# A change to a kernel

A Trainium2 kernel in raw Bass. Each change is traced through the code before it is run; then its result is given, and at the end why.

## The inputs

From the reference program:

~~~python
kernel_name = 'mk_adaln_d1_jaxref_r8_506a92'
~~~

The reference program's inputs, by name, type and shape:

~~~text
L0_attn_x: float32 [4, 512, 128]
L0_attn_wq: float32 [128, 1024]
L0_attn_wk: float32 [128, 256]
L0_attn_wv: float32 [128, 256]
L0_attn_wr: float32 [128, 64]
L0_attn_wo: float32 [1024, 128]
L0_ffn_w_router: float32 [128, 8]
L0_ffn_w_up: float32 [7, 128, 512]
L0_ffn_w_gate: float32 [7, 128, 512]
L0_ffn_w_down: float32 [7, 512, 128]
L0_ffn_ws_up: float32 [128, 512]
L0_ffn_ws_gate: float32 [128, 512]
L0_ffn_ws_down: float32 [512, 128]
L0_c: float32 [4, 128]
L0_wmod: float32 [128, 768]
~~~

## The kernel

This version passes the check below. Parts that the changes do not touch are left out, as marked.

~~~python
from contextlib import ExitStack
import concourse.bass as bass
from concourse import mybir
import numpy as np
F32 = mybir.dt.float32
F16 = mybir.dt.float16
U32 = mybir.dt.uint32
ALU = mybir.AluOpType
ACT = mybir.ActivationFunctionType
AX_X = mybir.AxisListType.X
P = 128
B, T, DIM = 4, 512, 128
H, KV, HD, NODES = 16, 4, 64, 4
TB = T // P
NT = B * TB
NH = B * H
STEPS = NH * TB
HALF = HD // 2
SPAN = 8
PAIRS = H // 2
GROUP = H // KV
E, HID = 8, 512
SORTED = (B * T + (E - 1) * (P - 1)) // P
ROW = DIM + 2
TOKENS = B * T
UNITS, PIECES, PIECE = E, 6, 256
LAST = (B - 1) * TB
BIG = 32768.0
MAGIC = 12582912.0
TURN = 2.0 ** 14
TURN_ALL = float(np.float32(TURN / (2 * np.pi)))
TURN_HIGH = 2607.0
TURN_LOW = float(np.float32(TURN / (2 * np.pi) - TURN_HIGH))
TWO_PI = float(np.float32(2 * np.pi))
EPS = 1e-5
def block_kernel(nc, x, wq, wk, wv, wr, wo, w_router, w_up, w_gate, w_down, ws_up, ws_gate, ws_down,
                 c, wmod, inv_freq, out):
    ctx = ExitStack()
    with ctx:
        def sb(name, shape, dt=F32):
            return ctx.enter_context(nc.sbuf_tensor(name, shape, dt))
        def sem(name):
            return ctx.enter_context(nc.semaphore(name))
        ctx.enter_context(nc.allow_non_contiguous_dma(reason="small transposed loads"))
        psum = ctx.enter_context(nc.psum_tensor("psum", [P, 8, 512], F32))
        bank = [psum[:, i, :] for i in range(8)]
# ... lines 47 to 50 left out
        identbig = sb("identbig", [P, P], F16)
        causal = sb("causal", [P, T], F16)
        before = sb("before", [P, P], F16)
# ... lines 54 to 83 left out
        NS = NT * H
# ... lines 85 to 92 left out
        RED = int(np.sum(_rotary_frequencies()[0] * (T - 1) >= 3.14))
        COLS = 2 * SPAN
        posT = sb("posT", [P, TOKENS], F16)
        PIECED = 3 * 2 * COLS
# ... lines 97 to 103 left out
        R = [sb(f"R{u}", [P, TB, 2, 3, HD]) for u in range(2)]
# ... lines 105 to 108 left out
        QK = sb("QK", [P, 2, 3, T])
        QK_flat = QK[:, :, :, :].rearrange("p u j t -> p (u j t)")
        mk = sb("mk", [P, B, 3, T], F16)
        RING = 2
        mring = sb("mring", [P, RING, 3, T], F16)
        probs = sb("probs", [P, 7, T])
        expA, expB = probs[:, 0:3, :], probs[:, 3:7, :]
        negmax = [sb(f"negmax{g}", [P, 2]) for g in range(4)]
        den = [sb(f"den{g}", [P, 2]) for g in range(4)]
        rden = [sb(f"rden{g}", [P, 2]) for g in range(4)]
        coef = [sb(f"coef{g}", [P, 2]) for g in range(4)]
# ... lines 120 to 151 left out
        halves_d = nc.dram_tensor("weight_halves", [UNITS, P, 2, 3, HID], F16, kind="Internal").ap()
        xs_d = nc.dram_tensor("sorted_rows", [SORTED * P + TOKENS, ROW], F32, kind="Internal").ap()
        yt_d = nc.dram_tensor("expert_rows", [TOKENS + SORTED * P, DIM], F32, kind="Internal").ap()
        w_sh = R[0][:, :, :, :, :].rearrange("p t e j d -> p (t e j d)").bitcast(F16).rearrange(
            "p (l k n) -> p l k n", l=2, k=3)
        AHEAD, UPS, DNS = 4, 3, 4
# ... lines 158 to 182 left out
        passed = red_flat[:, 168:168 + SORTED * (E - 1)].rearrange("p (t e) -> p t e", e=E - 1)
        rbuf = sb("rbuf", [P, 4 * NT * E])
        rl = rbuf[:, 0:NT * E].rearrange("p (t e) -> p t e", e=E)
        rr = rbuf[:, NT * E:4 * NT * E].rearrange("p (k t e) -> p k t e", k=3, e=E)
        rm = sb("rm", [P, 4, NT])
        one16 = sb("one16", [P, NT + 1, E], F16)
        def halves_of(b):
            where = rbuf[:, 0:T] if b == 0 else hT[:, (b - 1) * T:b * T]
            return where.bitcast(F16).rearrange("p (l t) -> p l t", l=2)
        names = """c_in wr_in loaded x_in0 x_in1 x_in2 x_in3 out_done const_done ident_done
            mm_in0 mm_in1 c_exp c_step mod_mm mod_raw mod_sign mod_mag mod_done
            gcol_done ga_mm ga_ev hs_hi hs_lo bn_s bn_a var_e std_dev rs_step xn_done xn_a xn_t h_ready zeros_done big_done
            lg_mm lg_ev rank_s rank_m w_tanh l_mem mem16 sel_a sel_b sel_cp code_p code_e gap_done
            codes_done pos_mm pr_pos row_mm row_ev mk_t mk_ev w_step w_done
            turn_step ang_mm ang_abs trig_done qk_mm prod_done add_done q_done kd_done
            k2_done kt_done k_done t_done t_ev v_mm v_ev scores_done negmax_done exp_done rden_done coef_done
            wa_done acc_done pt_done pt_ev pv_done y_ev wo_mm att_done x1_done
            r_mm r_ev r_step r_sub r_exp r_norm r_one r_pick rank_mm place_step
            place_done ids_step ids_done c_row h2_copy h2_low h0_copy h0_low
            hr_t hr_ev tok_done sent gc_done gb_mm gb_ev zero_set zero_done w_in w_hi w_lo w_out sh_in
            wt0 wt1 wt2 wt3 ud_in up_mm up_in dn_in
            sg0 sg1 sg2 sg3 sg4 sg5 xt_mm xt_hi xt_lo gu_mm silu_done hid_done hid_hi hid_lo down_mm sh_mul sh_add
            y_row y_out0 y_out1 y_out2 y_out3 back0 back1 back2 back3 b_mul fin_done""".split()
        S = {n: sem(n) for n in names}
        def places(k):
            n, s = k // TB, k % TB
            i = 6 * n + (0, 1, 2, 4)[s]
            return [(i + j) % 4 for j in range(1 if s < 2 else 2)]
        last_use, before_use = {}, []
        for k in range(STEPS):
            before_use.append(max([last_use[i] for i in places(k) if i in last_use], default=None))
            for i in places(k):
                last_use[i] = k
        def score_area(k, e):
            b_, w = places(k), (k % TB + 1) * P
            return bank[b_[0]][:, e * w:(e + 1) * w] if len(b_) == 1 else bank[b_[e]][:, 0:w]
        def score_pair(k):
            b_, w = places(k), (k % TB + 1) * P
            if len(b_) == 1:
                return bank[b_[0]][:, 0:2 * w].rearrange("p (e t) -> p e t", e=2)
            return psum[:, b_[0]:b_[0] + 2, 0:w]
        def angle_tile(k):
            n, s = k // TB, k % TB
            if s == 1 and n % SPAN < TB and n // SPAN + 1 < NH // SPAN:
                return n // SPAN * TB + n % SPAN
            return None
        turns = [("t", 0), ("t", 1)]
        for k in range(STEPS + 2 * TB):
            if k + 2 < STEPS:
                turns.append(("t", k + 2))
            if 0 <= k - 4 < STEPS:
                turns.append(("pt", k - 4))
            if angle_tile(k) is not None:
                turns.append(("a", angle_tile(k)))
        turn_of = {what: i for i, what in enumerate(turns)}
        def turn_bank(what):
            return bank[4 + turn_of[what] % 3]
        def wait_turn(eng, what):
            i = turn_of[what] - 3
            if i >= 0:
                kind, number = turns[i]
                eng.wait_ge(S[{"t": "t_ev", "pt": "pt_ev", "a": "ang_abs"}[kind]], TB + 2 * number + 2 if kind == "a" else number + 1)
        block = ctx.enter_context(nc.Block())
        def piece(m, q):
            k, half = q // 2, q % 2
            if k < 2:
                src = (ws_up, ws_gate)[k] if m == 0 else (w_up, w_gate)[k][m - 1]
                src = src[:, half * PIECE:(half + 1) * PIECE]
            else:
                src = (ws_down if m == 0 else w_down[m - 1])[half * PIECE:(half + 1) * PIECE, :].rearrange(
                    "(c p) n -> p c n", p=P)
            return src, halves_d[m, :, :, k, half * PIECE:(half + 1) * PIECE]
        @block.sync
        def _(sp):
            sp.dma_start(c_t[:, :], c.rearrange("b d -> d b")).then_inc(S["c_in"], 16)
            sp.dma_start(w_mod[:, :], wmod).then_inc(S["c_in"], 16)
            sp.dma_start(freq[:, :], inv_freq).then_inc(S["c_in"], 16)
# ... lines 260 to 275 left out
            def load_piece(i):
                src = piece(i // PIECES, i % PIECES)[0]
                dst = wst[:, :] if i % PIECES < 4 else wst[:, :].rearrange("p (c n) -> p c n", c=2)
                sp.dma_start(dst, src).then_inc(S["w_in"], 16)
            def keep_piece(i):
                sp.wait_ge(S["w_lo"], i + 1)
                sp.dma_start(piece(i // PIECES, i % PIECES)[1], whl[:, :, :]).then_inc(S["w_out"], 16)
            sp.wait_ge(S["mk_ev"], 6)
            sp.wait_ge(S["zeros_done"], 2 * RING + 1)
            for n in range(NH):
                b, h, r = n // H, n % H, n % RING
                if n >= RING:
                    sp.wait_ge(S["scores_done"], 2 * TB * (n - RING + 1))
                sp.dma_start(mring[0:NODES, r, :, :], mk[h * NODES:(h + 1) * NODES, b, :, :]).then_inc(S[f"mm_in{r}"], 16)
                i = n - RING
                if 0 <= i - 1 < UNITS * PIECES:
# ... lines 292 to 303 left out
            def tile_weights(j):
                e = sp.value_load(ids_u[0:1, j:j + 1], min_val=0, max_val=E - 2)
                sp.dma_start(w_gate_t[:, j % AHEAD, :, :],
                             halves_d[1:E, :, :, 1, :][bass.ds(e, 1)].rearrange("a p l n -> p (a l) n")
                             ).then_inc(S[f"wt{j % AHEAD}"], 16)
# ... lines 309 to 329 left out
        def _(pool):
            pool.memset(zero[:, :], 0.0).then_inc(S["const_done"], 1)
            pool.wait_ge(S["const_done"], 1)
            pool.affine_select(out=big_row[:, :], in_=zero[:, :], compare_op=ALU.not_equal, fill=BIG, base=-32,
                               pattern=[[-1, 1]], channel_multiplier=1).then_inc(S["big_done"], 1)
            for t_, v in ((one_half, 0.5), (ident, 0.0), (ident16, 0.0), (identbig, 0.0), (causal, 0.0), (before, 1.0),
                          (ones16, 1.0), (half_pi, float(np.pi / 2))):
                pool.memset(t_[:, :], v).then_inc(S["const_done"], 1)
            pool.iota(rank8[:, :], [[-1, E]], base=E, channel_multiplier=0,
                      allow_small_or_imprecise_dtypes=True).then_inc(S["const_done"], 1)
            pool.wait_ge(S["const_done"], 10)
            for t_, v in ((ident, 1.0), (ident16, 1.0), (identbig, BIG)):
                pool.affine_select(out=t_[:, :], in_=t_[:, :], compare_op=ALU.not_equal, fill=v, base=0,
                                   pattern=[[-1, P]], channel_multiplier=1).then_inc(S["ident_done"], 1)
            pool.affine_select(out=causal[:, :], in_=causal[:, :], compare_op=ALU.is_ge, fill=-BIG, base=T - P,
                               pattern=[[-1, T]], channel_multiplier=1).then_inc(S["ident_done"], 1)
            pool.affine_select(out=before[:, :], in_=before[:, :], compare_op=ALU.is_gt, fill=0.0, base=0,
# ... lines 347 to 353 left out
            pool.iota(tile_no[:, :], [[1, SORTED]], base=0, channel_multiplier=0,
                      allow_small_or_imprecise_dtypes=True).then_inc(S["const_done"], 1)
            pool.wait_ge(S["const_done"], 17)
            pool.wait_ge(S["zeros_done"], 2 * RING + 1)
# ... lines 358 to 364 left out
            def split_rows(i, high, low, src):
                pool.tensor_copy(high, src).then_inc(S["hs_hi"], 1)
                pool.wait_ge(S["hs_hi"], i + 1)
                pool.tensor_tensor(low, src, high, ALU.subtract).then_inc(S["hs_lo"], 1)
# ... lines 369 to 384 left out
                def over_slot(t_):
                    return t_.unsqueeze(2).to_broadcast([P, TB, HD])
# ... lines 387 to 391 left out
                        def halves(t_, a):
                            return t_.rearrange("p t e (j a f) -> p (t e) j a f", j=2, a=2)[:, :, :, a, :]
# ... lines 394 to 414 left out
            def coefficients(k):
                n, s = k // TB, k % TB
                a = (n // H * TB + s) * H + n % H
                pool.wait_ge(S["rden_done"], k + 1)
                pool.tensor_tensor(coef[k % 4][:, :], rden[k % 4][:, :], wslot[:, a, :], ALU.mult
                                   ).then_inc(S["coef_done"], 1)
# ... lines 421 to 426 left out
            def split(i):
                pool.wait_ge(S["w_in"], 16 * (i + 1))
                if i >= 1:
                    pool.wait_ge(S["w_out"], 16 * i)
                pool.tensor_copy(whl[:, 0, :], wst[:, :]).then_inc(S["w_hi"], 1)
                pool.wait_ge(S["w_hi"], i + 1)
                pool.tensor_tensor(whl[:, 1, :], wst[:, :], whl[:, 0, :], ALU.subtract).then_inc(S["w_lo"], 1)
# ... lines 434 to 465 left out
            def up_weights(j):
                e = pool.value_load(ids_u[0:1, j:j + 1], min_val=0, max_val=E - 2)
                if j >= UPS:
                    pool.wait_ge(S["up_mm"], 16 + j - UPS + 1)
                pool.tensor_copy(w_up_t32[:, j % UPS, :, :], w_ud32[:, bass.ds(e, 1), :, 0, :].rearrange("p a l n -> p (a l) n")
                                ).then_inc(S["up_in"], 1)
            def send_row(j):
                pool.wait_ge(S["y_row"], j + 1)
                pool.indirect_dma_start(
                    yt_d[:, :], bass.IndirectOffsetOnAxis(ap=xrows[:, j, DIM + 1:DIM + 2].bitcast(U32), axis=0),
                    yrows[j % 4], None).then_inc(S[f"y_out{j % 4}"], 16)
# ... lines 477 to 487 left out
        def _(act):
            def mask_rows(r):
                for kinds, sign in ((slice(0, 1), 1.0), (slice(1, 3), -1.0)):
                    t_ = mring[:, r, kinds, :]
                    act.activation(t_, big_row[:, :].unsqueeze(2).to_broadcast([P, t_.shape[1], T]), ACT.Copy, scale=sign
                                   ).then_inc(S["zeros_done"], 1)
            act.wait_ge(S["const_done"], 1)
# ... lines 495 to 497 left out
            act.wait_ge(S["c_in"], 48)
            act.activation(c_e[:, :], c_t[:, :], ACT.Exp, scale=-1.0).then_inc(S["c_exp"], 1)
            act.preload_act_table(ACT.Sqrt)
            act.activation(zero_rows[:, :, :], zero[:, :].unsqueeze(2).to_broadcast([P, SORTED, ROW]), ACT.Copy
                           ).then_inc(S["zeros_done"], 1)
            def deviations(turn, t0, t1):
                act.wait_ge(S["var_e"], turn + 1)
                act.activation(sd[:, t0:t1], ve[:, t0:t1], ACT.Sqrt).then_inc(S["std_dev"], 1)
            def modulate(turn, b, src):
                which, dst = (0, hT) if turn == 0 else (3, h2T)
                act.wait_ge(S["xn_t"], turn * B + b + 1)
                act.activation(dst[:, b * T:(b + 1) * T], src, ACT.Identity,
                               bias=mod[:, which, b:b + 1], scale=mod[:, which + 1, b:b + 1]
                               ).then_inc(S["h_ready"], 1)
            deviations(0, 0, NT)
            act.preload_act_table(ACT.Exp)
            act.wait_ge(S["rs_step"], 5)
            for t_ in range(NT):
                if t_ % TB >= 2:
                    act.activation(xn[:, t_, :], x1[:, t_, :], ACT.Identity, bias=rs[:, 2, t_:t_ + 1],
                                   scale=rs[:, 1, t_:t_ + 1]).then_inc(S["xn_a"], 1)
            act.wait_ge(S["mod_done"], 3)
            for b in range(B):
# ... lines 521 to 527 left out
            def keep_value(g):
                act.wait_ge(S["v_mm"], g + 1)
                act.activation(v_b[:, g % 3, :, :].rearrange("p t d -> p (t d)"), psM[:, 0:TB * HD], ACT.Copy
                               ).then_inc(S["v_ev"], 1)
            keep_value(0)
            def keep_mask(i):
                kind, half = i // 2, i % 2
                act.wait_ge(S["mk_t"], i + 1)
                act.activation(mk[0:HD, half * 2:half * 2 + 2, kind, :],
                               bank16[(0, 1, 2, 3, 6, 0)[i]][0:HD, :].rearrange("p (b t) -> p b t", b=2), ACT.Copy,
                               scale=BIG).then_inc(S["mk_ev"], 1)
            def keep_positions(b):
                act.wait_ge(S["row_mm"], b + 1)
                act.activation(posT[0:PIECED, b * T:(b + 1) * T], bank[(4, 4, 6, 0)[b]][0:PIECED, :], ACT.Copy, scale=1.0 / TURN
                               ).then_inc(S["row_ev"], 1)
            def trigonometry(j):
                sine, cosine = [trig[:, j % 2, i, :, :, :, :].rearrange("p h t s f -> p (h t s f)") for i in range(2)]
                act.wait_ge(S["ang_abs"], TB * (2 * j + 1))
                if j:
                    act.activation(sine, sine, ACT.Sin, scale=-TWO_PI).then_inc(S["trig_done"], 1)
                act.activation(cosine, cosine, ACT.Sin, scale=-TWO_PI, bias=half_pi[:, 0:1]).then_inc(S["trig_done"], 1)
            for i in range(4):
                keep_mask(i)
# ... lines 551 to 553 left out
            for t_ in range(TB):
                act.wait_ge(S["ang_abs"], t_ + 1)
                act.activation(trig[:, 0, 0, :, t_, :, :].rearrange("p h s f -> p h (s f)"),
                               bank[(5, 1, 2, 3)[t_]][:, :].rearrange("p (h c) -> p h c", h=SPAN), ACT.Sin, scale=-TWO_PI
                               ).then_inc(S["trig_done"], 1)
            for b in range(1, B):
                keep_positions(b)
            trigonometry(0)
            act.wait_ge(S["w_step"], 3)
            act.activation(lmax[:, 0, :], lmax[:, 0, :], ACT.Tanh, scale=0.5).then_inc(S["w_tanh"], 1)
            act.wait_ge(S["w_tanh"], 1)
            for e in range(2):
                act.activation(wslot[:, :, e], lmax[:, 0, :], ACT.Identity, scale=0.5 - e, bias=one_half[:, 0:1]
                               ).then_inc(S["w_done"], 1)
            act.preload_act_table(ACT.Exp)
            def keep_qk(i):
                n, tb = i // TB, i % TB
                act.wait_ge(S["t_done"], i + 1)
                act.activation(QK[:, n % 2, :, tb * P:(tb + 1) * P], turn_bank(("t", i))[:, 0:3 * P].rearrange("p (j t) -> p j t", j=3),
                               ACT.Copy, scale=HD ** -0.25).then_inc(S["t_ev"], 1)
            def move_pt(k):
                n, ib = k // TB, k % TB
                w = ib + 1
                act.wait_ge(S["pt_done"], k + 1)
                if n >= 3:
                    act.wait_ge(S["pv_done"], (n - 3) // 2 + 1)
                act.activation(accT[:, n % 3, 0:w, ib * P:(ib + 1) * P],
                               turn_bank(("pt", k))[:, 0:w * P].rearrange("p (j i) -> p j i", j=w), ACT.Copy).then_inc(S["pt_ev"], 1)
            def exponentials(k):
                w = (k % TB + 1) * P
                if k >= 3:
                    act.wait_ge(S["wa_done"], k - 2)
                if k >= 4:
                    act.wait_ge(S["acc_done"], k - 3)
                for e in range(2):
                    area = score_area(k, e)
                    act.wait_ge(S["negmax_done"], 2 * k + e + 1)
                    act.activation((expB if e else expA)[:, k % (4 if e else 3), 0:w], area, ACT.Exp,
                                   scale=1.0 if k % TB < 2 else -1.0, bias=negmax[k % 4][:, e:e + 1], accum_out=den[k % 4][:, e:e + 1]
                                   ).then_inc(S["exp_done"], 1)
            def weigh_a(k):
                w = (k % TB + 1) * P
                if k >= 4:
                    act.wait_ge(S["pt_done"], k - 3)
                act.wait_ge(S["coef_done"], k + 1)
                act.activation(acc[k % 4][:, 0:w], expA[:, k % 3, 0:w], ACT.Copy, scale=coef[k % 4][:, 0:1]
                               ).then_inc(S["wa_done"], 1)
            def keep_y(p):
                act.wait_ge(S["pv_done"], p + 1)
                if p >= PAIRS:
                    act.wait_ge(S["wo_mm"], p // (PAIRS // 2) - 1)
                act.activation(yT[:, p % PAIRS, :], psM[:, :] if p < NH // 2 - 1 else bank[1][:, :], ACT.Copy
                               ).then_inc(S["y_ev"], 1)
            keep_qk(0)
            for k in range(STEPS + 2 * TB):
                n, s = k // TB, k % TB
                if k + 1 < STEPS:
                    keep_qk(k + 1)
                if 0 <= k - 5 < STEPS:
                    move_pt(k - 5)
                if 0 <= k - 2 < STEPS:
                    weigh_a(k - 2)
                if k == STEPS + 2:
                    act.preload_act_table(ACT.Sqrt)
                    deviations(1, 0, LAST)
                if s == 2 and (n == 5 or n % SPAN == 4 and n >= SPAN) and n // SPAN + 1 < NH // SPAN:
                    act.preload_act_table(ACT.Sin)
                    trigonometry(n // SPAN + 1)
                    act.preload_act_table(ACT.Exp)
                if k < STEPS:
                    exponentials(k)
                if s == 2 and n % 2 == 1 and n >= 3:
                    keep_y((n - 3) // 2)
                if s == 2 and n % GROUP == 2 and n // GROUP + 1 < B * KV:
                    keep_value(n // GROUP + 1)
            def token_rows(b):
                act.wait_ge(S["hr_t"], b + 1)
                act.activation(hrows[:, b * TB:(b + 1) * TB, 0:DIM],
                               bank[5 if b % 2 else 7][:, :].rearrange("p (t d) -> p t d", t=TB), ACT.Copy
                               ).then_inc(S["hr_ev"], 1)
            modulate(1, 0, bank[4][:, :])
# ... lines 635 to 643 left out
            def gate(i):
                act.wait_ge(S["gu_mm"], i + 1)
                if i >= 2:
                    act.wait_ge(S["hid_done"], i - 1)
                act.activation(gateb[i % 2], bank[i % 2][:, :], ACT.Silu).then_inc(S["silu_done"], 1)
            def upper_half(i):
                act.wait_ge(S["hid_done"], i + 1)
                if i >= 2:
                    act.wait_ge(S["down_mm"], i - 1)
                act.activation(hid16[i % 2][:, 0, :], hidden[i % 2], ACT.Copy).then_inc(S["hid_hi"], 1)
            def sorted_high(g):
                w = min(4, SORTED - 4 * g) * P
                act.wait_ge(S["xt_mm"], g + 1)
                act.activation(xsT[:, 0, 4 * g * P:4 * g * P + w], bank[4 + g % 2][:, 0:w], ACT.Copy).then_inc(S["xt_hi"], 1)
            def expert_row(j):
                act.wait_ge(S["down_mm"], 16 + j + 1)
                if j >= 4:
                    act.wait_ge(S[f"y_out{j % 4}"], 16 * (j // 4))
                act.activation(yrows[j % 4], bank[6 + j % 2][:, 0:P], ACT.Copy,
                               scale=xrows[:, j, DIM:DIM + 1]).then_inc(S["y_row"], 1)
            for i in range(16):
                gate(i)
# ... lines 666 to 692 left out
        def _(dve):
# ... lines 694 to 699 left out
            def statistics(turn, t0, t1):
                for t_ in range(t0, t1):
                    if turn == 0 and t_ % TB == 0:
                        dve.wait_ge(S[f"x_in{t_ // TB}"], 16)
                    dve.bn_stats(stats[:, t_, :], x1[:, t_, :]).then_inc(S["bn_s"], 1)
            def variances(turn, t0, t1):
                first_ = NT if turn else 0
                dve.wait_ge(S["bn_s"], first_ + t1)
                for t_ in range(t0, t1):
                    dve.bn_aggr(mv[:, t_, :], stats[:, t_, :]).then_inc(S["bn_a"], 1)
                dve.wait_ge(S["bn_a"], first_ + t1)
                dve.tensor_scalar(ve[:, t0:t1], mv[:, t0:t1, 1], EPS, None, ALU.add).then_inc(S["var_e"], 1)
            def normalize(turn, t0, t1):
                r0, r1, r2 = [rs[:, i, t0:t1] for i in range(3)]
                dve.wait_ge(S["std_dev"], turn + 1)
                dve.reciprocal(r0, sd[:, t0:t1]).then_inc(S["rs_step"], 1)
                steps = 5 if turn else 0
                steps += 4 * max(turn - 1, 0)
                dve.wait_ge(S["rs_step"], steps + 1)
                dve.tensor_tensor(r1, r0, r0, ALU.mult).then_inc(S["rs_step"], 1)
# ... lines 720 to 743 left out
            dve.tensor_scalar(gsign[:, :, :], g_raw, 0.0, 2.0, ALU.is_ge, ALU.mult).then_inc(S["mod_sign"], 1)
            dve.scalar_tensor_tensor(gmag[:, :, :], g_raw, -1.0, g_raw, ALU.mult, ALU.max).then_inc(S["mod_sign"], 1)
            dve.wait_ge(S["mod_sign"], 2)
            dve.tensor_scalar(gmag[:, :, :], gmag[:, :, :], 0.25, None, ALU.max).then_inc(S["mod_mag"], 1)
            dve.wait_ge(S["mod_mag"], 1)
            dve.scalar_tensor_tensor(g_raw, gsign[:, :, :], -1.0, gmag[:, :, :], ALU.add, ALU.mult
# ... lines 750 to 754 left out
            def turn_pieces():
# ... lines 756 to 758 left out
                dve.wait_ge(S["ident_done"], 8)
                dve.tensor_reduce(in_piece, row_of, AX_X, ALU.add).then_inc(S["turn_step"], 1)
                dve.tensor_reduce(in_block, row_of.rearrange("p i c -> p c i"), AX_X, ALU.add).then_inc(S["turn_step"], 1)
                dve.wait_ge(S["turn_step"], 2)
                dve.tensor_tensor(f_low, freq[:, :], f_high16, ALU.subtract).then_inc(S["turn_step"], 1)
# ... lines 764 to 782 left out
                def table(dst, g, f0, f1, sign):
                    n = f1 - f0
                    dve.scalar_tensor_tensor(dst, in_block.unsqueeze(2).to_broadcast([P, 2 * COLS, n]), sign,
                                             g[:, f0:f1].unsqueeze(1).to_broadcast([P, 2 * COLS, n]), ALU.mult, ALU.mult
                                             ).then_inc(S["turn_step"], 1)
# ... lines 788 to 793 left out
            L = lg.rearrange("p (a n) -> p a n", n=NODES)
            M = member
# ... lines 796 to 838 left out
            def angle_place(j, t_, i):
                return trig[:, j % 2, i, :, t_, :, :].rearrange("p h s f -> p h (s f)")
            def over_heads(b_):
                return b_[:, :].rearrange("p (h c) -> p h c", h=SPAN)
            for t_ in range(TB):
                dve.wait_ge(S["ang_mm"], t_ + 1)
                y_ = over_heads(bank[(5, 1, 2, 3)[t_]])
                dve.tensor_scalar(angle_place(0, t_, 1).bitcast(U32), y_.bitcast(U32), 0x7FFFFFFF, None, ALU.bitwise_and).then_inc(S["ang_abs"], 1)
            dve.tensor_tensor(dif, sA, sB, ALU.subtract).then_inc(S["w_step"], 1)
            dve.wait_ge(S["w_step"], 1)
            dve.tensor_tensor(dif, dif, L, ALU.mult).then_inc(S["w_step"], 1)
            dve.wait_ge(S["w_step"], 2)
            dve.tensor_reduce(lmax[:, 0, :], dif, AX_X, ALU.add).then_inc(S["w_step"], 1)
            def keep_angles(a):
                if a == 0:
                    dve.wait_ge(S["zero_done"], 32)
                dve.wait_ge(S["ang_mm"], TB + a + 1)
                dve.tensor_copy(angle_place(a // TB + 1, a % TB, 0), over_heads(turn_bank(("a", a)))
                                ).then_inc(S["ang_abs"], 1)
            def size_angles(a):
                dve.tensor_scalar(angle_place(a // TB + 1, a % TB, 1).bitcast(U32),
                                  over_heads(turn_bank(("a", a))).bitcast(U32), 0x7FFFFFFF, None, ALU.bitwise_and
                                  ).then_inc(S["ang_abs"], 1)
            def products(n, e):
                dve.wait_ge(S["qk_mm"], n + 1)
                dve.wait_ge(S["trig_done"], TB + 1 + 2 * (n // SPAN))
                if n >= 1 and e == 0:
                    dve.wait_ge(S["add_done"], 2 * n)
                src = psM.rearrange("p (t j f) -> p t j f", t=TB, f=HALF)
                for i, dst in ((1, pc), (0, ps)):
                    table = trig[:, n // SPAN % 2, i, n % SPAN, :, e, :]
                    dve.tensor_tensor(dst[:, :, e, :].rearrange("p t (j f) -> p t j f", f=HALF), src,
                                      table.unsqueeze(2).to_broadcast([P, TB, 4, HALF]), ALU.mult
                                      ).then_inc(S["prod_done"], 1)
            for n in range(2):
                for e in range(2):
                    products(n, e)
            def row_max(k):
                if k % TB < 2:
                    dve.wait_ge(S["scores_done"], 2 * k + 2)
                    dve.tensor_reduce(negmax[k % 4][:, :], score_pair(k), AX_X, ALU.max, negate=True
                                      ).then_inc(S["negmax_done"], 2)
                    return
                w = (k % TB + 1) * P
                for e in range(2):
                    dve.wait_ge(S["scores_done"], 2 * k + e + 1)
                    dve.tensor_tensor_reduce(score_area(k, e), score_area(k, e), causal[:, T - w:T], -1.0, 3e38,
                                             ALU.add, ALU.min, accum_out=negmax[k % 4][:, e:e + 1]
                                             ).then_inc(S["negmax_done"], 1)
            def inverse_sums(k):
                dve.wait_ge(S["exp_done"], 2 * k + 2)
                dve.reciprocal(rden[k % 4][:, :], den[k % 4][:, :]).then_inc(S["rden_done"], 1)
            def weigh_b(k):
                w = (k % TB + 1) * P
                dve.wait_ge(S["wa_done"], k + 1)
                dve.scalar_tensor_tensor(acc[k % 4][:, 0:w], expB[:, k % 4, 0:w], coef[k % 4][:, 1:2], acc[k % 4][:, 0:w],
                                         ALU.mult, ALU.add).then_inc(S["acc_done"], 1)
            def residual(i):
                b = i // 2
                dve.wait_ge(S["wo_mm"], i + 1)
                rows = psM.rearrange("p (t d) -> p t d", t=TB)
                dve.tensor_tensor(rows, rows, garow[:, b:b + 1, :].to_broadcast([P, TB, DIM]), ALU.mult
                                  ).then_inc(S["att_done"], 1)
                dve.wait_ge(S["att_done"], i + 1)
                if i:
                    dve.wait_ge(S["x1_done"], i)
                dve.tensor_tensor(x1[:, b * TB:(b + 1) * TB, :], rows, x1[:, b * TB:(b + 1) * TB, :], ALU.add
                                  ).then_inc(S["x1_done"], 1)
            for k in range(STEPS + 3):
                n, s = k // TB, k % TB
                if k < STEPS:
                    row_max(k)
                if k >= 1 and angle_tile(k - 1) is not None:
                    keep_angles(angle_tile(k - 1))
                if k >= 3:
                    weigh_b(k - 3)
                if 1 <= k <= STEPS:
                    inverse_sums(k - 1)
                if k >= 1 and angle_tile(k - 1) is not None:
                    size_angles(angle_tile(k - 1))
                if s < 2 and n + 2 < NH:
                    products(n + 2, s)
# ... lines 921 to 927 left out
            def hidden_row(i):
                dve.wait_ge(S["silu_done"], i + 1)
                dve.wait_ge(S["up_mm"], i + 1)
                if i >= 2:
                    dve.wait_ge(S["hid_lo"], i - 1)
                dve.tensor_tensor(hidden[i % 2], bank[2 + i % 2][:, :], gateb[i % 2], ALU.mult).then_inc(S["hid_done"], 1)
            def low_hidden(i):
                dve.wait_ge(S["hid_hi"], i + 1)
                dve.tensor_tensor(hid16[i % 2][:, 1, :], hidden[i % 2], hid16[i % 2][:, 0, :], ALU.subtract
                                  ).then_inc(S["hid_lo"], 1)
            def shared_rows(b):
                rows = bank[6 + b % 2][:, :].rearrange("p (t d) -> p t d", t=TB)
                dve.wait_ge(S["down_mm"], 4 * b + 4)
                dve.wait_ge(S["gb_ev"], 1)
                dve.tensor_tensor(rows, rows, garow[:, b:b + 1, :].to_broadcast([P, TB, DIM]), ALU.mult
                                  ).then_inc(S["sh_mul"], 1)
                dve.wait_ge(S["sh_mul"], b + 1)
                dve.tensor_tensor(x1[:, b * TB:(b + 1) * TB, :], rows, x1[:, b * TB:(b + 1) * TB, :], ALU.add
                                  ).then_inc(S["sh_add"], 1)
            def sorted_low(g):
                w = min(4, SORTED - 4 * g) * P
                cols = slice(4 * g * P, 4 * g * P + w)
                dve.wait_ge(S["xt_hi"], g + 1)
                dve.tensor_tensor(xsT[:, 1, cols], bank[4 + g % 2][:, 0:w], xsT[:, 0, cols], ALU.subtract
                                  ).then_inc(S["xt_lo"], 1)
            def choose():
                dve.wait_ge(S["r_mm"], 1)
                dve.tensor_copy(rl[:, :, :].rearrange("p t e -> p (t e)"), bank[4][:, 0:NT * E]).then_inc(S["r_ev"], 1)
                dve.wait_ge(S["r_ev"], 1)
                dve.tensor_reduce(rm[:, 0, :], rl[:, :, :], AX_X, ALU.max).then_inc(S["r_step"], 1)
                dve.wait_ge(S["r_step"], 1)
                top = rm[:, 0, :].unsqueeze(2).to_broadcast([P, NT, E])
# ... lines 960 to 964 left out
                dve.wait_ge(S["r_step"], 3)
                dve.tensor_reduce(rm[:, 1, :], rr[:, 2, :, :], AX_X, ALU.max).then_inc(S["r_step"], 1)
                dve.wait_ge(S["r_step"], 4)
                first_top = rm[:, 1, :].unsqueeze(2).to_broadcast([P, NT, E])
                dve.tensor_tensor(one16[:, 0:NT, :], rr[:, 2, :, :], first_top, ALU.is_equal).then_inc(S["r_one"], 1)
                dve.tensor_tensor(rr[:, 1, :, :], rr[:, 2, :, :], first_top, ALU.is_equal).then_inc(S["r_pick"], 1)
            def weights():
                dve.wait_ge(S["r_exp"], 1)
                dve.tensor_reduce(rm[:, 2, :], rr[:, 0, :, :], AX_X, ALU.add).then_inc(S["r_norm"], 1)
                dve.wait_ge(S["r_norm"], 1)
                dve.reciprocal(rm[:, 3, :], rm[:, 2, :]).then_inc(S["r_norm"], 1)
                dve.wait_ge(S["r_norm"], 2)
                dve.wait_ge(S["wo_mm"], 2 * B)
                dve.tensor_scalar(hrows[:, :, DIM], rm[:, 3, :], 2.0, None, ALU.mult).then_inc(S["c_row"], 1)
            def find_places():
# ... lines 980 to 989 left out
                dve.wait_ge(S["place_step"], 4)
                dve.tensor_reduce(below, below_all, AX_X, ALU.add).then_inc(S["place_step"], 1)
                dve.wait_ge(S["place_step"], 5)
                dve.scalar_tensor_tensor(first, below, float(P), floor8[:, :], ALU.mult, ALU.max).then_inc(S["place_step"], 1)
                dve.wait_ge(S["place_step"], 6)
                dve.tensor_tensor(rr[:, 2, :, :], ranks[:, 0:NT, :], first.unsqueeze(1).to_broadcast([P, NT, E]), ALU.add
# ... lines 996 to 999 left out
                dve.wait_ge(S["place_step"], 8)
                dve.tensor_reduce(place, rr[:, 2, :, :], AX_X, ALU.add).then_inc(S["place_step"], 1)
                dve.wait_ge(S["place_step"], 9)
                dve.tensor_copy(place_u, place).then_inc(S["place_done"], 1)
            def find_experts():
                dve.tensor_tensor(passed, below[:, 1:E].unsqueeze(1).to_broadcast([P, SORTED, E - 1]),
                                  tile_no[:, :].unsqueeze(2).to_broadcast([P, SORTED, E - 1]), ALU.is_le).then_inc(S["ids_step"], 1)
                dve.wait_ge(S["ids_step"], 1)
                dve.tensor_reduce(ids, passed, AX_X, ALU.add).then_inc(S["ids_step"], 1)
                dve.wait_ge(S["ids_step"], 2)
                dve.tensor_scalar(ids_u, ids, float(E - 2), None, ALU.min).then_inc(S["ids_done"], 1)
            def down_weights(j):
                e = dve.value_load(ids_u[0:1, j:j + 1], min_val=0, max_val=E - 2)
                if j >= DNS:
                    dve.wait_ge(S["down_mm"], 16 + j - DNS + 1)
                dve.tensor_copy(w_dn_t32[:, j % DNS, :, :], w_ud32[:, bass.ds(e, 1), :, 1, :].rearrange("p a l n -> p (a l) n")
                                ).then_inc(S["dn_in"], 1)
# ... lines 1017 to 1065 left out
        def _(pe):
# ... lines 1067 to 1073 left out
            def norm_rows(turn, b, dst):
                if turn:
                    pe.wait_ge(S["xn_done"], NT // 2 + (b + 1) * TB)
                else:
                    pe.wait_ge(S["xn_done"], (b + 1) * TB // 2)
                    pe.wait_ge(S["xn_a"], (b + 1) * TB // 2)
                for tb in range(TB):
                    mm_ = pe.transpose(dst[:, tb * P:(tb + 1) * P], xn[:, b * TB + tb, :], ident[:, :])
                mm_.then_inc(S["xn_t"], 1)
# ... lines 1083 to 1085 left out
            for i in range(2):
                pe.wait_ge(S["h_ready"], 2 * i + 2)
                for t_ in range(NT // 2):
                    tile = i * NT // 2 + t_
                    mm_ = pe.matmul(bank[4 + i][:, t_ * 64:(t_ + 1) * 64], hT[:, tile * P:(tile + 1) * P], w_r[:, :],
                                    start=True, stop=True)
                mm_.then_inc(S["lg_mm"], 1)
            pe.wait_ge(S["mod_raw"], 1)
            pe.wait_ge(S["gcol_done"], B)
            for b in range(B):
                mm_ = pe.matmul(psM[:, b * DIM:(b + 1) * DIM], gcol[b], ident[:, :], start=True, stop=True)
            mm_.then_inc(S["ga_mm"], 1)
            pe.wait_ge(S["loaded"], 16 * 7)
            pe.wait_ge(S["ga_ev"], 1)
            def three(dst, w, x_, start, stop):
                for j, (wl, xl) in enumerate(((0, 0), (0, 1), (1, 0))):
                    mm_ = pe.matmul(dst, w[wl], x_[xl], start=start and j == 0, stop=stop and j == 2)
                return mm_
            def rows_of(b, tb):
                return [halves_of(b)[:, l, tb * P:(tb + 1) * P] for l in range(2)]
            def project_value(g):
                b = g // KV
                pe.wait_ge(S["hs_lo"], 3 + TB * b)
                for tb in range(TB):
                    mm_ = three(psM[:, tb * HD:(tb + 1) * HD], rows_of(b, tb),
                                [w_v[:, l, (g % KV) * HD:(g % KV + 1) * HD] for l in range(2)], True, True)
                mm_.then_inc(S["v_mm"], 1)
            def project(n):
                b, h = n // H, n % H
                pe.wait_ge(S["hs_lo"], 3 + TB * b)
                for tb in range(TB):
                    mm_ = three(psM[:, tb * P:(tb + 1) * P], rows_of(b, tb), [w_qk[:, l, h, :] for l in range(2)], True, True)
                mm_.then_inc(S["qk_mm"], 1)
            project_value(0)
            pe.wait_ge(S["lg_ev"], 2)
            pe.wait_ge(S["mem16"], 1)
            for i in range(2):
                for b in (2 * i, 2 * i + 1):
                    for to in range(TB):
                        for ti in range(to + 1):
                            o = (b % 2 * TB + to) * 64
                            mm_ = pe.matmul(bank[4 + i][:, o:o + 64], before[:, :] if ti == to else ones16[:, :],
                                            member16[:, (b * TB + ti) * 64:(b * TB + ti + 1) * 64],
                                            start=(ti == 0), stop=(ti == to))
# ... lines 1130 to 1132 left out
            def mask_rows(i):
                kind, half = i // 2, i % 2
                if kind:
                    pe.wait_ge(S["sel_cp"], kind)
                if i == 5:
                    pe.wait_ge(S["mk_ev"], 1)
                src = member16 if kind == 0 else sel16[:, kind - 1, :]
                dst = bank16[(0, 1, 2, 3, 6, 0)[i]]
                for t_ in range(NT // 2):
                    tile = half * NT // 2 + t_
                    mm_ = pe.transpose(dst[0:HD, t_ * P:(t_ + 1) * P], src[:, tile * 64:(tile + 1) * 64], ident16[:, :])
                mm_.then_inc(S["mk_t"], 1)
            def position_rows(b):
                pe.wait_ge(S["pr_pos"], 2 if b < 2 else 4)
                if b == 1:
                    pe.wait_ge(S["row_ev"], 1)
# ... lines 1149 to 1158 left out
            def angles(dst, j, t_):
# ... lines 1160 to 1163 left out
                turns_ = [t_[0:PIECED, half * COLS:(half + 1) * COLS, :] for t_ in (turns_all, turns_off, turns_low)]
                pe.matmul(high, at, turns_[0], start=True, stop=False)
                pe.matmul(low, at, turns_[1][:, :, RED:HALF], start=False, stop=False)
                for i in range(2):
                    pe.matmul(high, identbig[:, :], whole[:, i:i + 1].unsqueeze(2).to_broadcast([P, COLS, RED]),
                              start=False, stop=False)
                pe.matmul(high, at, turns_[1][:, :, 0:RED], start=False, stop=False)
                return pe.matmul(high, at, turns_[2], start=False, stop=True)
            for i in range(4):
                mask_rows(i)
# ... lines 1174 to 1176 left out
            pe.wait_ge(S["turn_step"], 18)
            pe.wait_ge(S["row_ev"], 1)
            pe.wait_ge(S["pr_pos"], 4)
            pe.wait_ge(S["mk_ev"], 4)
            for t_ in range(TB):
                angles(bank[(5, 1, 2, 3)[t_]], 0, t_).then_inc(S["ang_mm"], 1)
            for b in range(1, B):
                position_rows(b)
            pe.wait_ge(S["mk_ev"], 6)
            pe.wait_ge(S["prod_done"], 4)
            project(1)
            pe.wait_ge(S["prod_done"], 8)
            project(2)
            def flip(i):
                n, tb = i // TB, i % TB
                u = n % 2
                pe.wait_ge(S["q_done"], n + 1)
                pe.wait_ge(S["k_done"], n + 1)
                wait_turn(pe, ("t", i))
                psT = turn_bank(("t", i))
                for e in range(2):
                    pe.transpose(psT[:, e * P:(e + 1) * P], R[u][:, tb, e, 0:2, :].rearrange("p c d -> p (c d)"),
                                 ident[:, :])
                pe.transpose(psT[:, 2 * P:3 * P], ktok[u][:, tb, :, :].rearrange("p c d -> p (c d)"), ident[:, :]
                             ).then_inc(S["t_done"], 1)
            def scores(k):
                n, s = k // TB, k % TB
                u, r, w = n % 2, n % RING, (s + 1) * P
                rows = slice(s * P, w)
                pe.wait_ge(S["t_ev"], k + 1)
                pe.wait_ge(S[f"mm_in{r}"], 16 * (n // RING + 1))
                if before_use[k] is not None:
                    pe.wait_ge(S["exp_done"], 2 * before_use[k] + 2)
                for e in range(2):
                    o = score_area(k, e)
                    pe.matmul(o, QK[:, u, e, rows], QK[:, u, 2, 0:w], start=True, stop=False)
                    if s < 2:
                        pe.matmul(o, mring[:, r, 1 + e, rows], mring[:, r, 0, 0:w], start=False, stop=False)
                        mm_ = pe.matmul(o[:, s * P:w], identbig[:, :], causal[:, T - P:T], start=False, stop=True)
                    else:
                        mm_ = pe.matmul(o, mring[:, r, 1 + e, rows], mring[:, r, 0, 0:w], start=False, stop=True)
                    mm_.then_inc(S["scores_done"], 1)
            def prob_rows(k):
                ib = k % TB
                pe.wait_ge(S["acc_done"], k + 1)
                wait_turn(pe, ("pt", k))
                psPT = turn_bank(("pt", k))
                for jb in range(ib + 1):
                    mm_ = pe.transpose(psPT[:, jb * P:(jb + 1) * P], acc[k % 4][:, jb * P:(jb + 1) * P], ident[:, :])
                mm_.then_inc(S["pt_done"], 1)
            def values(p):
                pe.wait_ge(S["pt_ev"], 2 * TB * (p + 1))
                pe.wait_ge(S["prod_done"], 4 * min(NH, 2 * p + 6))
                if p == NH // 2 - 1:
                    pe.wait_ge(S["exp_done"], 2 * STEPS)
                dst = psM if p < NH // 2 - 1 else bank[1]
                for jb in range(TB):
                    for u in range(2):
                        mm_ = pe.matmul(dst[u * HD:(u + 1) * HD, jb * P:T], v_b[:, p // 2 % 3, jb, :],
                                        accT[:, (2 * p + u) % 3, jb, jb * P:T], start=(jb == 0), stop=(jb == TB - 1))
                mm_.then_inc(S["pv_done"], 1)
            def last_rows(p0, p1):
                if p0 == PAIRS // 2:
                    pe.wait_ge(S["y_ev"], PAIRS * (B - 1) + PAIRS - 1)
                    pe.matmul(psM.rearrange("p (a e) -> p a e", e=E), ident16[:, :],
                              one16[:, NT:NT + 1, :].to_broadcast([P, T // E, E]), start=True, stop=False)
                for p in range(p0, p1):
                    pe.wait_ge(S["y_ev"], PAIRS * (B - 1) + p + 1)
                    for tb in range(TB):
                        mm_ = pe.matmul(psM[:, tb * P:(tb + 1) * P], yT[:, p, tb * P:(tb + 1) * P], w_o[:, p, :],
                                        start=False, stop=p == PAIRS - 1 and tb == TB - 1)
                if p1 == PAIRS:
                    mm_.then_inc(S["wo_mm"], 1)
            def attention_rows(i):
                h0, h1 = i % 2 * PAIRS // 2, (i % 2 + 1) * PAIRS // 2
                pe.wait_ge(S["y_ev"], PAIRS // 2 * (i + 1))
                pe.wait_ge(S["prod_done"], 4 * min(NH, H // 2 * (i + 1) + 7))
                for tb in range(TB):
                    for p in range(h0, h1):
                        mm_ = pe.matmul(psM[:, tb * P:(tb + 1) * P], yT[:, p, tb * P:(tb + 1) * P], w_o[:, p, :],
                                        start=(p == h0), stop=(p == h1 - 1))
                mm_.then_inc(S["wo_mm"], 1)
# ... lines 1259 to 1290 left out
            def logits(b):
                pe.wait_ge(S["h_ready"], B + b + 1)
                for t_ in range(b * TB, (b + 1) * TB):
                    mm_ = pe.matmul(bank[4][:, t_ * E:(t_ + 1) * E], h2T[:, t_ * P:(t_ + 1) * P], w_rt[:, :],
                                    start=True, stop=True)
                if b == B - 1:
                    mm_.then_inc(S["r_mm"], 1)
            def token_rows(b):
                dst = bank[5 if b % 2 else 7]
                for tb in range(TB):
                    mm_ = pe.transpose(dst[:, tb * P:(tb + 1) * P], h2T[:, b * T + tb * P:b * T + (tb + 1) * P],
                                       ident[:, :])
                mm_.then_inc(S["hr_t"], 1)
            def ranks():
                pe.wait_ge(S["r_one"], 1)
                out_ = bank[4][:, 0:(NT + 1) * E]
                pe.matmul(out_, before[:, :], one16[:, :, :].rearrange("p t e -> p (t e)"), start=True, stop=False)
                for t_ in range(NT):
                    mm_ = pe.matmul(out_[:, (t_ + 1) * E:(NT + 1) * E].rearrange("p (t e) -> p t e", e=E), ones16[:, :],
                                    one16[:, t_:t_ + 1, :].to_broadcast([P, NT - t_, E]), start=False, stop=t_ == NT - 1)
                mm_.then_inc(S["rank_mm"], 1)
            def free_gates(i):
                if i >= 2:
                    pe.wait_ge(S["silu_done"], i - 1)
                    pe.wait_ge(S["hid_done"], i - 1)
            def shared_gate_up(i):
                t_, c_ = i // TB, i % TB
                if t_:
                    pe.wait_ge(S["h2_low"], t_)
                else:
                    pe.wait_ge(S["h0_low"], 1)
                free_gates(i)
                rhs = [h2[:, l, t_ * T:(t_ + 1) * T] for l in range(2)]
                for dst, k, done in ((bank[i % 2], 1, "gu_mm"), (bank[2 + i % 2], 0, "up_mm")):
                    three(dst[:, :], [w_sh[:, l, k, c_ * P:(c_ + 1) * P] for l in range(2)], rhs, True, True
                          ).then_inc(S[done], 1)
            def shared_down(i):
# ... lines 1328 to 1332 left out
                if c_ == 0:
                    pe.matmul(bank[6 + t_ % 2][:, :].rearrange("p (a e) -> p a e", e=E), ident16[:, :],
                              one16[:, NT:NT + 1, :].to_broadcast([P, T // E, E]), start=True, stop=False)
                pe.wait_ge(S["hid_lo"], i + 1)
                for tb in range(TB):
                    mm_ = three(bank[6 + t_ % 2][:, tb * P:(tb + 1) * P],
                                [hid16[i % 2][:, l, tb * P:(tb + 1) * P] for l in range(2)],
                                [w_sh[:, l, 2, c_ * P:(c_ + 1) * P] for l in range(2)], False, c_ == TB - 1 and tb == TB - 1)
                mm_.then_inc(S["down_mm"], 1)
            def sorted_columns(g):
                pe.wait_ge(S[f"sg{g}"], 16)
                if g == 0:
                    pe.wait_ge(S["place_done"], 1)
                elif g == 1:
                    pe.wait_ge(S["hr_ev"], B)
                else:
                    pe.wait_ge(S["xt_lo"], g - 1)
                for j in range(4 * g, min(4 * g + 4, SORTED)):
                    mm_ = pe.transpose(bank[4 + g % 2][:, j % 4 * P:(j % 4 + 1) * P], xrows[:, j, 0:DIM], ident[:, :])
                mm_.then_inc(S["xt_mm"], 1)
# ... lines 1353 to 1425 left out
_INS = ['L0_attn_x', 'L0_attn_wq', 'L0_attn_wk', 'L0_attn_wv', 'L0_attn_wr', 'L0_attn_wo', 'L0_ffn_w_router',
        'L0_ffn_w_up', 'L0_ffn_w_gate', 'L0_ffn_w_down', 'L0_ffn_ws_up', 'L0_ffn_ws_gate', 'L0_ffn_ws_down',
        'L0_c', 'L0_wmod']
_OUTS = [((B, T, DIM), 'float32')]
def _rotary_frequencies():
    e = np.arange(0, HD, 2, dtype=np.float32) / np.float32(HD)
    f = np.float32(1.0) / np.power(np.float32(10000.0), e, dtype=np.float32)
    return np.ascontiguousarray(np.broadcast_to(f.astype(np.float32), (P, HALF)))
def kernel(**inputs):
# ... lines 1435 to 1440 left out
    for name in _INS:
        a = _np.ascontiguousarray(inputs[name])
        arrays[f"in_{name}_dram"] = a
        args.append(nc.dram_tensor(f"in_{name}_dram", a.shape, _mybir.dt.from_np(a.dtype), kind="ExternalInput").ap())
    f = _rotary_frequencies()
    arrays["rotary_frequencies_dram"] = f
    args.append(nc.dram_tensor("rotary_frequencies_dram", f.shape, _mybir.dt.from_np(f.dtype), kind="ExternalInput").ap())
    for i, (shape, dtype) in enumerate(_OUTS):
        dt = _mybir.dt.from_np(_np.dtype(dtype))
        args.append(nc.dram_tensor(f"out_{i}_dram", shape, dt, kind="ExternalOutput").ap())
# ... lines 1451 to 1455 left out
~~~

## The check

Each version is built for the chip and then run in the instruction-level simulator with its race detector on. The run must end, and the outputs must be finite and agree with the reference within bounds. A version can fail by a data race, a semaphore race, a deadlock, NaN or inf, wrong values, a read of memory that it has not written, or a refusal by the build. The simulator fills memory that was never written with NaN and refuses most reads of bytes that still belong to an earlier tile.

## Change 1, to the kernel above

~~~diff
--- before.py
+++ after.py
@@ -216,11 +216,6 @@
         def score_area(k, e):
             b_, w = places(k), (k % TB + 1) * P
             return bank[b_[0]][:, e * w:(e + 1) * w] if len(b_) == 1 else bank[b_[e]][:, 0:w]
-        def score_pair(k):
-            b_, w = places(k), (k % TB + 1) * P
-            if len(b_) == 1:
-                return bank[b_[0]][:, 0:2 * w].rearrange("p (e t) -> p e t", e=2)
-            return psum[:, b_[0]:b_[0] + 2, 0:w]
         def angle_tile(k):
             n, s = k // TB, k % TB
             if s == 1 and n % SPAN < TB and n // SPAN + 1 < NH // SPAN:
@@ -589,7 +584,7 @@
                     area = score_area(k, e)
                     act.wait_ge(S["negmax_done"], 2 * k + e + 1)
                     act.activation((expB if e else expA)[:, k % (4 if e else 3), 0:w], area, ACT.Exp,
-                                   scale=1.0 if k % TB < 2 else -1.0, bias=negmax[k % 4][:, e:e + 1], accum_out=den[k % 4][:, e:e + 1]
+                                   scale=-1.0, bias=negmax[k % 4][:, e:e + 1], accum_out=den[k % 4][:, e:e + 1]
                                    ).then_inc(S["exp_done"], 1)
             def weigh_a(k):
                 w = (k % TB + 1) * P
@@ -874,11 +869,6 @@
                 for e in range(2):
                     products(n, e)
             def row_max(k):
-                if k % TB < 2:
-                    dve.wait_ge(S["scores_done"], 2 * k + 2)
-                    dve.tensor_reduce(negmax[k % 4][:, :], score_pair(k), AX_X, ALU.max, negate=True
-                                      ).then_inc(S["negmax_done"], 2)
-                    return
                 w = (k % TB + 1) * P
                 for e in range(2):
                     dve.wait_ge(S["scores_done"], 2 * k + e + 1)
@@ -1210,11 +1200,7 @@
                 for e in range(2):
                     o = score_area(k, e)
                     pe.matmul(o, QK[:, u, e, rows], QK[:, u, 2, 0:w], start=True, stop=False)
-                    if s < 2:
-                        pe.matmul(o, mring[:, r, 1 + e, rows], mring[:, r, 0, 0:w], start=False, stop=False)
-                        mm_ = pe.matmul(o[:, s * P:w], identbig[:, :], causal[:, T - P:T], start=False, stop=True)
-                    else:
-                        mm_ = pe.matmul(o, mring[:, r, 1 + e, rows], mring[:, r, 0, 0:w], start=False, stop=True)
+                    mm_ = pe.matmul(o, mring[:, r, 1 + e, rows], mring[:, r, 0, 0:w], start=False, stop=True)
                     mm_.then_inc(S["scores_done"], 1)
             def prob_rows(k):
                 ib = k % TB
~~~

### Trace

1. The diff, hunk by hunk.
- Hunk 1 removes the helper `score_pair`, a view of PSUM banks 0 to 3 over both score areas of a step.
- Hunk 2 makes the `scale` of the Exp in `exponentials` -1.0 for every k. It touches the score areas, `negmax`, `den`, `expA` and `expB`.
- Hunk 3 removes the `k % TB < 2` branch of `row_max`, with its wait `scores_done >= 2k+2` and its increment of 2 on `negmax_done`. Steps s = 0 and 1 now run the `tensor_tensor_reduce` loop, which reads `causal` and writes the score area in place.
- Hunk 4 removes the `s < 2` branch of `scores`: the `identbig` by `causal` matmul goes, and the mask matmul carries `stop=True` and the `scores_done` increment.

2. Is `score_pair` still called? Its only printed caller is the removed branch of `row_max`. `score_area` stays and serves all three engines, so no printed line refers to the missing name.

3. Do the semaphore counts still agree? `scores` increments `scores_done` by 1 per e, so twice per step, as before. `row_max` now increments `negmax_done` by 1 per e, which is also 2 per step. For k = 255 the totals are 512 each. The Exp waits for `2 * k + e + 1`, at most 512. The ring wait `2 * TB * (n - RING + 1)` on `scores_done` meets the same counts. Each of the two semaphores has one incrementing engine, so the waits can be met and are unambiguous.

4. Are the values right for s < 2? The reduce is given `ALU.add`, -1.0, 3e38 and `ALU.min`. Read together with the Exp of scale -1.0 that s = 2 and 3 already use, it stores -(score + causal) in the area and min of that, which is -max, in `negmax`. The Exp then gives exp(score + causal - max). For s = 0, w = 128 and the slice is `causal[:, 384:512]`, the block that the removed matmul used. For s = 1, w = 256 and the slice is `causal[:, 256:512]`. With `base=T - P` = 384, entry (p, t) is kept at 0 where 384 + p - t >= 0, so columns 256 to 383 are all 0 and columns 384 to 511 are the triangle. The removed matmul added BIG times -BIG there and the new path adds -32768. The size matches that of s = 2 and 3, and the triangle falls on the diagonal block. The arithmetic is consistent.

5. Is the operand legal? One input is in PSUM, `causal` is fp16 in SBUF, and the output is fp32 in PSUM. The Trainium skill, "PSUM — Partial Sum Buffer", allows VectorE one tensor input from PSUM and 4-byte writes to it. `causal` is written by the `affine_select` that increments `ident_done`, and VectorE waits `ident_done >= 8` in `turn_pieces` ahead of the main loop. The rest of that function is left out.

6. Where do the score areas lie? `places(k)` takes i = 6n + (0, 1, 2, 4)[s], with one bank for s < 2 and two otherwise.
- k = 0: bank 0, w = 128; e = 0 is columns 0:128, e = 1 is columns 128:256.
- k = 1: bank 1, w = 256; e = 0 is columns 0:256, e = 1 is columns 256:512.
- k = 2: banks 2 and 3, one per e. k = 3: banks 0 and 1, one per e.
- k = 4 (n = 1, i = 6): bank 2 for both e. k = 5: bank 3 for both e.
- k = 252 (n = 63, i = 378): bank 2 for both e. k = 253: bank 3 for both e.
For s < 2 both areas therefore share one bank on all 128 partitions, whereas for s >= 2 each has its own.

7. What did the removed branch order? It waited `scores_done >= 2 * k + 2`, so all matmuls into the bank had completed before VectorE read it. It then incremented `negmax_done` by 2 at once, so neither Exp started before VectorE had left the bank. Both guards go with the branch.

8. TensorE against VectorE, k = 0. The mask matmul of e = 0 raises `scores_done` to 1. `row_max(0)` with e = 0 waits `scores_done >= 2 * k + e + 1` = 1 and then reads and writes bank 0, columns 0:128. On TensorE the next instructions are the two matmuls of e = 1 into bank 0, columns 128:256. Is there a wait between them? The three waits of `scores` (`t_ev`, `mm_in{r}`, `exp_done`) stand before `for e in range(2)`, and the loop body has none. Nothing holds the e = 1 matmuls until the reduce ends, and nothing holds the reduce until they end, since that needs the value 2. The PSUM page of step 5 states that two engines on the same bank and quadrant at once raise a collision even at disjoint columns, and that guarding must go by bank and quadrant, not by address. The TensorE write and the VectorE access to bank 0 are unordered.

9. VectorE against ScalarE, k = 0. The reduce for e = 0 raises `negmax_done` to 1. The Exp for e = 0 waits for 1 and reads bank 0, columns 0:128. VectorE meanwhile runs the reduce for e = 1, which waits only `scores_done >= 2` and writes bank 0, columns 128:256. No wait on `exp_done` precedes it; `inverse_sums` comes later in the loop. This is a second unordered pair on the same bank. The Exp for e = 0 is also ordered only after `scores_done` = 1, so it is unordered with the e = 1 matmuls as well.

10. Does the flag on the second group harm the values? The e = 1 matmul with `start=True` clears the written-bits of the bank but leaves data. The e = 0 group has issued its last matmul by then, so no partial sum is overwritten.

11. Bank reuse. `before_use` is unchanged: k = 3 reuses banks 0 and 1 and waits `exp_done >= 2 * 1 + 2` = 4. The Exps counted there waited `negmax_done` up to 4, so the new in-place writes are finished before the bank is rewritten. For `negmax[k % 4]`, the previous reader is the Exp of step k - 4. At k = 4, `before_use` is 2, so the matmuls wait `exp_done >= 6`, which covers the Exps of step 0. At k = 5 the wait is again 6 and covers step 1.

12. Weighing. The counts, values, operands and reuse waits close. The fault lies in steps 8 and 9: for s = 0 and 1 both areas share a bank, and the per-e waits leave TensorE, VectorE and ScalarE unordered on it. The missing order holds on every schedule and is met first at k = 0 in bank 0, between the e = 1 matmuls and the e = 0 reduce. The forecast is a data race in the form of a PSUM bank conflict.

Verdict before the run: it fails with a data race (chance of passing: 6 in 100).

### Result

The version failed with a data race.

~~~text
PsumBankConflict: PSUM bank conflict (core 0): DVE READ(psum) and the earlier PE WRITE(psum) both use PSUM bank 0, partitions 0-31, and nothing orders them: the earlier instruction is PE instruction #404 and engine DVE is only synchronized with PE instructions through #402.
Prior Instruction I-11334 :  PE Matmult out=[dt.float32@psum_set+128:[[4096, 128], [1, 128]]] in=[dt.float16@mring_set:[[3072, 128], [1, 128]], dt.float16@mring_set+1024:[[3072, 128], [1, 128]]] start_tensor_calc=False stop_tensor_calc=True tile_size=(128, 128) tile_position=(0, 0)  update:S[scores_done]++1
Current Instruction I-7334 : DVE TENSOR_TENSOR_REDUCE_ADD_MIN wait:S[scores_done]>=1 out=[dt.float32@psum_set:[[4096, 128], [1, 128]], dt.float32@negmax0_set:[[2, 128], [1, 1]]] in=[dt.float32@psum_set:[[4096, 128], [1, 128]], dt.float16@causal_set+384:[[512, 128], [1, 128]], 300000000000000000000000000000000000000, -1] isa_opcode=174 verify=True op_name=TENSOR_TENSOR_REDUCE_ADD_MIN rd1_en=True subdim=0 shape=CustomDveShape.TTSS imm2=0.0 row=1 perf_max=0 stateful=False 
~~~

## Why change 1 failed

Another version passed the same check. Against the failing version:

~~~diff
--- before.py
+++ after.py
@@ -582,7 +582,7 @@
                     act.wait_ge(S["acc_done"], k - 3)
                 for e in range(2):
                     area = score_area(k, e)
-                    act.wait_ge(S["negmax_done"], 2 * k + e + 1)
+                    act.wait_ge(S["negmax_done"], 2 * k + (e + 1 if k % TB >= 2 else 2))
                     act.activation((expB if e else expA)[:, k % (4 if e else 3), 0:w], area, ACT.Exp,
                                    scale=-1.0, bias=negmax[k % 4][:, e:e + 1], accum_out=den[k % 4][:, e:e + 1]
                                    ).then_inc(S["exp_done"], 1)
@@ -871,7 +871,7 @@
             def row_max(k):
                 w = (k % TB + 1) * P
                 for e in range(2):
-                    dve.wait_ge(S["scores_done"], 2 * k + e + 1)
+                    dve.wait_ge(S["scores_done"], 2 * k + (e + 1 if k % TB >= 2 else 2))
                     dve.tensor_tensor_reduce(score_area(k, e), score_area(k, e), causal[:, T - w:T], -1.0, 3e38,
                                              ALU.add, ALU.min, accum_out=negmax[k % 4][:, e:e + 1]
                                              ).then_inc(S["negmax_done"], 1)
~~~

At k = 0, `places(0)` gives bank 0 alone, so `score_area` puts e = 0 at columns 0:128 and e = 1 at 128:256. The first reduce in `row_max` waits `scores_done >= 2 * k + e + 1` = 1, which the e = 0 mask matmul raises (#402). TensorE then issues the two e = 1 matmuls without a wait. I-11334 (#404, `psum_set+128`) is the second, and nothing orders it with I-7334.

The rule comes from the Trainium skill, "PSUM — Partial Sum Buffer": two engines must not use one bank and quadrant at once, even at disjoint columns. The message applies the same rule.

In the original kernel the per-e wait of `row_max` ran only for s >= 2, where each e has its own bank; s < 2 waited for `2 * k + 2`.

The repair in `row_max` restores that value for s < 2, so both reduces follow all four matmuls. The repair in `exponentials` waits `negmax_done >= 2 * k + 2`, which removes the second fault, ScalarE reading the bank while VectorE writes it. Both add real order. A version with only one of them was not run.

A chip would be harmed whenever the accesses overlap: that page reports a collision error and wrong data.

The trace in hindsight. No step that the verdict rests on is false; step 5 only misspeaks in saying that the rest of `turn_pieces` is left out, since some of its later lines are printed. Step 8 decided it: it named bank 0 at k = 0, the wait met at 1, and the e = 1 matmuls against the e = 0 reduce, the pair in the message. The second fault of step 9 is not reported, since the run stopped earlier; the passing version closes it with the `negmax_done` wait. Step 4 inferred the meaning of the `tensor_tensor_reduce` arguments from the s >= 2 path, and the passing version bears that out in the simulator. Step 5 rested on left-out lines for the place where `turn_pieces` is called, and steps 2 and 3 on printed callers and increments only.

To carry over. When a special branch is folded into a general path with per-part waits, list the PSUM bank of each part for the folded cases. Where two parts share a bank and quadrant, each engine must wait for the previous engine's last access to that bank, not only to its own columns.
